# A change to a kernel

A Trainium2 kernel in raw Bass. Each change is traced through the code before it is run; then its result is given, and at the end why.

## The inputs

The reference program's inputs, by name, type and shape:

~~~text
L0_attn_x: float32 [2, 2048, 128]
L0_attn_W_in: float32 [642, 128]
L0_attn_conv_w: float32 [384, 1, 4]
L0_attn_conv_b: float32 [384]
L0_attn_A_log: float32 [2]
L0_attn_dt_bias: float32 [2]
L0_attn_D_skip: float32 [2]
L0_attn_W_out: float32 [128, 256]
L0_ffn_w_gate: float32 [128, 8]
L0_ffn_w_noise: float32 [128, 8]
L0_ffn_Wd: float32 [8, 128, 64]
L0_ffn_bd: float32 [8, 64]
L0_ffn_Wu: float32 [8, 64, 128]
L0_ffn_bu: float32 [8, 128]
L1_attn_W_q: float32 [128, 128]
L1_ffn_router_w: float32 [8, 128]
L1_ffn_w1: float32 [8, 512, 128]
L1_ffn_b1: float32 [8, 512]
L1_ffn_w2: float32 [8, 128, 512]
L1_ffn_b2: float32 [8, 128]
~~~

## The kernel

This version passes the check below. Parts that the changes do not touch are left out, as marked.

~~~python
from contextlib import ExitStack
import concourse.bass as bass
from concourse import mybir
F32 = mybir.dt.float32
F32R = mybir.dt.float32r
I32 = mybir.dt.int32
U32 = mybir.dt.uint32
ALU = mybir.AluOpType
ACT = mybir.ActivationFunctionType
AX = mybir.AxisListType
P = 128
TILE = 512
CH = TILE // P
NT = 8
NB = 2
NCHUNK = NT * CH
H = 2
N = 64
TAPS = 4
HIST = TAPS - 1
NE = 8
# ... lines 22 to 25 left out
T = NT // NB * TILE
TC = T // P
BLK = 512
NCAP = T // BLK
NBK = 2 * T // BLK + NE - 1
# ... lines 31 to 39 left out
class Steps:
    def __init__(self, sem, per):
        self.sem, self.per = sem, per
    def begin(self, t, k=0):
        self.base, self.k = t * self.per, k
    def inc(self, ins):
        ins.then_inc(self.sem, 1)
        self.k += 1
    def wait(self, eng, back=0):
        eng.wait_ge(self.sem, self.base + self.k - back)
    def then(self, eng, op, *args, **named):
        if self.k:
            self.wait(eng)
        self.inc(op(*args, **named))
    def end(self):
        assert self.k == self.per, (self.sem, self.k, self.per)
# ... lines 56 to 61 left out
def advance(part, n):
    for _ in range(n):
        next(part, None)
# ... lines 65 to 101 left out
    ((MOE, 11, 3), (SSD, 5, 1)),
    ((SSD, 6, 1),),
    (),
# ... lines 105 to 112 stand in the diff
        if i == 0:
            after_first()
def in_round(table, i, b, stages):
# ... lines 116 to 124 left out
def build_kernel(nc, x, xT, W_inT, conv_w, conv_b, A_log, dt_bias, D_skip, W_outT, w_gate, WdT, bd,
                 Wu, bu, Wq, router_wT, w1T, w2T, bias, const, sel, pad, out, wd, cs_d, xs_d, ys_d, yc_d, dc_d):
    ctx = ExitStack()
    with ctx:
        def sb(name, shape, dt=F32):
            return ctx.enter_context(nc.sbuf_tensor(name, shape, dt))
        def bank(name):
            return ctx.enter_context(nc.psum_tensor(name, [P, 512], F32))
        def sem(name):
            return ctx.enter_context(nc.semaphore(name))
# ... lines 135 to 175 left out
        BC = [sb(f"BC{b}", [P, TILE]) for b in range(NB)]
# ... lines 177 to 182 left out
        E = sb("E", [P, H, CH, P])
# ... lines 184 to 199 left out
        x2T = xT_sb
# ... lines 201 to 208 left out
        half = sb("half", [P, CH])
        route = [sb(f"ra{n}", s) for n, s in
                 (("lg", [P, CH, NE]), ("m1", [P, CH]), ("m2", [P, CH]), ("key", [P, CH, NE]),
                  ("kmax", [P, CH]), ("oh1", [P, CH, NE]), ("oh2", [P, CH, NE]),
                  ("d", [P, CH]), ("e2", [P, CH]), ("g", [P, CH, NE]), ("sum", [P, CH]))]
        g16 = sb("g16", [P, CH, 2, 2 * NE], F32R)
        gT = sb("gT", [4 * NE, TILE], F32R)
# ... lines 216 to 222 stand in the diff
        lg, key, gz, oh1, oh2, rank = (sb(f"rb{n}", [P, TC, NE]) for n in ("lg", "key", "gz", "oh1", "oh2", "rank"))
        m1, m2, km, dd, e2, den = (sb(f"rb{n}", [P, TC]) for n in ("m1", "m2", "km", "d", "e2", "den"))
        LEAD = TC // 2
        sumA, sumB, sumC = (sb(f"sum{n}", [P, LEAD + TC, NE]) for n in "ABC")
# ... lines 227 to 232 stand in the diff
        ej = sb("ej", [P, NBK])
        kb = [sb(f"kb{b}", [P, NBK]) for b in range(NB)]
# ... lines 235 to 239 left out
        RH, RU, RY, RD, LAG = 4, 3, 6, 8, 2
        ORDER = tuple(range(NT))
# ... lines 242 to 260 left out
        ps = [bank(f"ps{i}") for i in range(8)]
        ps4 = [p[:, :].rearrange("p (c q) -> p c q", c=CH) for p in ps]
        up_bank, down_bank = (0, 1, 3), (2, 6)
        LATE = NT - 2
# ... lines 265 to 280 left out
        s_tap = Steps(sem("s_tap"), 9)
# ... lines 282 to 292 left out
        s_state = Steps(sem("s_state"), CH * H)
        s_yd, s_yg = sem("s_yd"), sem("s_yg")
        s_ln = {k: (Steps(sem(f"s_{k}"), (2 if k == "ln4" else 1) + CH + (CH - 1)),
# ... lines 296 to 307 left out
        s_ra, s_raexp = Steps(sem("s_ra"), 19), sem("s_rae")
        s_pad, s_wst = sem("s_pad"), sem("s_wst")
        s_rwc = sem("s_rwc")
        s_KIp, s_Gr, s_KI = sem("s_KIp"), sem("s_Gr"), sem("s_KI")
# ... lines 312 to 318 stand in the diff
        s_wup, s_wdown = [sem(f"s_wup{b}") for b in range(2)], [sem(f"s_wdown{b}") for b in range(2)]
        s_did0, s_did, s_gdif, s_gsel = sem("s_did0"), sem("s_did"), sem("s_gdif"), sem("s_gsel")
# ... lines 321 to 325 left out
        s_off, s_cst = Steps(sem("s_off"), 5), sem("s_cst")
# ... lines 327 to 329 left out
        block = ctx.enter_context(nc.Block())
        def kept(n):
# ... lines 332 to 338 stand in the diff
            return pe.matmul(dst, a_lo, b_hi, start=False, stop=stop)
        @block.sync
        def _(sp_):
# ... lines 342 to 356 left out
            def keep(t):
                sp_.wait_ge(s_w, 2 * (t + 1))
                sp_.dma_start(wd[t, :, :], wst[:, :, :].rearrange("p k q -> p (k q)").bitcast(F32)).then_inc(s_wst, 16)
            def tile(t, b):
# ... lines 361 to 369 left out
                if t >= 1:
                    sp_.wait_ge(s_ln["ln1"][0].sem, s_ln["ln1"][0].per * (t - 1) + 1)
# ... lines 372 to 390 left out
            def load_x(n):
                b, j = divmod(n, NBK)
                if j == 0:
                    sp_.wait_ge(s_rb.sem, s_rb.per * b + R_SCHED)
                    sp_.wait_ge(s_scat, 16 * 2 * TC * (b + 1))
# ... lines 396 to 480 left out
        def ln_stats(dve, k, t, src):
            st = s_ln[k][0]
            sets = len(stats[k])
            bn, mv, _ = stats[k][t % sets]
# ... lines 485 to 491 left out
            for c in range(CH):
                st.wait(dve, back=CH - 1)
                ins = nc.vector.bn_aggr(mv[:, c, :], bn[:, c, :])
# ... lines 495 to 500 left out
        def ln_pool(pool, k, t):
            sets = len(stats[k])
            (_, mv, rstd), sh = stats[k][t % sets], shift[k][t % sets]
            L, r, per = nc.gpsimd, s_ln[k][2], 4
# ... lines 505 to 507 left out
            L.tensor_scalar(rstd[:], mv[:, :, 1], EPS, None, ALU.add).then_inc(r, 1)
            L.tensor_scalar(sh[:], mv[:, :, 0], -1.0, None, ALU.mult).then_inc(r, 1)
            pool.wait_ge(r, per * t + 1)
            L.tensor_tensor(rstd[:], rstd[:], half[:], ALU.pow).then_inc(r, 1)
            pool.wait_ge(r, per * t + 3)
            L.tensor_tensor(sh[:], sh[:], rstd[:], ALU.mult).then_inc(r, 1)
        def ln_act(act, k, t, x):
            act.wait_ge(s_ln[k][2], 4 * (t + 1))
            for c in range(CH):
                ins = nc.scalar.activation(x[:, c, :], x[:, c, :], ACT.Identity,
                                           scale=stats[k][t % len(stats[k])][2][:, c:c + 1],
                                           bias=shift[k][t % len(stats[k])][:, c:c + 1])
            ins.then_inc(s_norm[k], 1)
        def twice(v):
            return v.unsqueeze(2).to_broadcast([P, CH, 2, NE])
        def over_e(v, n=CH):
            return v[:, :].unsqueeze(2).to_broadcast([P, n, NE])
        def over_c(v, n=CH):
            return v.unsqueeze(1).to_broadcast([P, n, NE])
        def router_dve(dve, t, logits, emptied):
            st = s_ra
            lg, m1, m2, key, kmax, oh1, oh2, d, e2, g, tot = route
            V = nc.vector
            st.begin(t)
            V.tensor_copy(lg[:], logits).then_inc(emptied, 1)
# ... lines 533 to 558 left out
            st.then(dve, V.tensor_tensor, oh2[:], oh2[:], over_e(e2), ALU.mult)
            yield
            st.then(dve, V.tensor_tensor, g[:], oh1[:], oh2[:], ALU.add)
            yield
            st.then(dve, V.tensor_tensor, g[:], g[:], over_e(tot), ALU.mult)
# ... lines 564 to 566 left out
            st.then(dve, V.tensor_tensor, g16[:, :, :, NE:2 * NE], twice(g[:]), g16[:, :, :, 0:NE].bitcast(F32),
                    ALU.subtract)
            yield
            st.end()
# ... lines 571 to 581 stand in the diff
                st.then(dve, V.tensor_tensor, key[:], src[:], over_e(m, TC), ALU.is_equal)
                yield
                st.then(dve, V.tensor_tensor, key[:], key[:], over_c(rev, TC), ALU.mult)
                yield
                st.then(dve, V.tensor_reduce, at, key[:], AX.X, ALU.max)
                yield
                st.then(dve, V.tensor_tensor, oh[:], key[:], at.unsqueeze(2).to_broadcast([P, TC, NE]),
                        ALU.is_equal)
                yield
            yield from first_of(lg, m1, kmax, oh1)
            st.then(dve, V.scalar_tensor_tensor, out=gz[:], in0=oh1[:], scalar=-3.0e38, in1=lg[:],
                    op0=ALU.mult, op1=ALU.add)
            yield
# ... lines 595 to 616 stand in the diff
            yield
# ... lines 618 to 626 stand in the diff
            yield
            st.then(dve, V.tensor_copy, cumA[:, 4:], nb[:])
            yield
# ... lines 630 to 632 left out
            st.then(dve, V.tensor_tensor, base[:], cumB[:, 4:], nb[:], ALU.subtract)
            yield
            st.then(dve, V.tensor_scalar, base[:], base[:], float(BLK), -1.0, ALU.mult, ALU.add)
            yield
# ... lines 637 to 648 stand in the diff
            yield
            st.then(dve, V.tensor_reduce, ej[:], le[:], AX.X, ALU.add)
# ... lines 651 to 657 left out
            st.then(dve, V.tensor_tensor, le[:], ej[:, :].unsqueeze(2).to_broadcast([P, NBK, NE]),
                    ecol.unsqueeze(1).to_broadcast([P, NBK, NE]), ALU.is_equal)
# ... lines 660 to 666 left out
        def sorter_act(act, b):
            act.wait_ge(s_rb.sem, s_rb.per * b + R_EXP2)
            nc.scalar.activation(e2[:], dd[:], ACT.Exp).then_inc(s_rbexp, 1)
            act.wait_ge(s_rb.sem, s_rb.per * b + R_GZ)
            nc.scalar.activation(gz[:], gz[:], ACT.Exp).then_inc(s_rbexp, 1)
        @block.tensor
        def _(pe):
# ... lines 674 to 687 left out
            def ssd(t, b, k):
                if k < H:
# ... lines 690 to 695 left out
                    for c in range(CH):
                        mm = pe.transpose(ps4[3][:, c, :], xs[b][:, h, c * P:(c + 1) * P], ident)
                    mm.then_inc(s_ssd, 1)
                elif k == 2:
                    pe.wait_ge(s_xdt, 2 * t + 2)
                    for c in range(CH):
                        mm = pe.transpose(ps4[3][:, c, 0:N], BC[b][0:N, c * P:(c + 1) * P],
                                          ident[0:N, 0:N])
                    mm.then_inc(s_ssd, 1)
# ... lines 705 to 707 left out
                    if t >= 1:
                        pe.wait_ge(s_ln["ln1"][0].sem, s_ln["ln1"][0].per * (t - 1) + LN_RES)
                    for c in range(CH):
                        q = slice(c * P, (c + 1) * P)
                        mm = pe.matmul(ps4[4][:, c, :], BC[b][0:N, q], C0[b][:, q], start=True, stop=True)
                    mm.then_inc(s_ssd, 1)
                elif k < 5:
                    h = k - 3
                    pe.wait_ge(s_Bw, 2 * t + h + 1)
                    if h == 0:
                        if t == 0:
                            pe.wait_ge(s_p0["act"], 4)
                        if t >= 1:
                            pe.wait_ge(s_state.sem, s_state.per * t)
# ... lines 722 to 725 left out
                    for c in range(CH):
                        mm = pe.matmul(ps4[2][0:N, c, :], Bw[:, h, c, :], xdt[:, h, c, :],
                                       start=True, stop=True)
                    mm.then_inc(s_ssd, 1)
                elif k < 7:
# ... lines 731 to 744 left out
                    for c in range(CH):
                        mm = pe.matmul(ps4[5][:, c, :], state[b][:, h, c, :], Cs[:, h, c * P:(c + 1) * P],
                                       start=False, stop=c == CH - 1, skip_group_check=True)
                    mm.then_inc(s_ssd, 1)
                elif k == 7:
# ... lines 750 to 753 left out
                    for c in range(CH):
                        for h in range(H):
                            mm = pe.matmul(ps4[4][:, c, :], yg[b][:, h, c * P:(c + 1) * P],
# ... lines 757 to 759 left out
            def moe(t, b, k):
                if k == 1:
# ... lines 762 to 764 left out
                    for c in range(CH):
                        mm = pe.transpose(A4[:, c, :], x1[b][:, c, :], ident)
                    mm.then_inc(s_moe, 1)
                elif k == 2:
# ... lines 769 to 771 left out
                    for c in range(CH):
                        mm = pe.matmul(B[:, c * NE:(c + 1) * NE], x1T[:, c * P:(c + 1) * P], wgate_sb[:],
                                       start=True, stop=True)
                    mm.then_inc(s_moe, 1)
# ... lines 776 to 787 left out
                elif k == 6:
                    pe.wait_ge(s_ra.sem, s_ra.per * (t + 1))
                    pe.wait_ge(s_moeA, 6 * t + A_H2)
                    for c in range(CH):
                        mm = pe.transpose(A4[0:4 * NE, c, :], g16[:, c, :, :].rearrange("p k e -> p (k e)").bitcast(F32), ident)
                    mm.then_inc(s_moe, 1)
# ... lines 794 to 801 left out
                elif k in (9, 10):
# ... lines 803 to 806 left out
                    for c in (0, 1) if k == 9 else (2, 3):
# ... lines 808 to 810 left out
                        mm = pe.matmul(ps4[5][:, c, :], gT[:, q], bu_r[:], start=False, stop=True)
                    if k == 10:
                        mm.then_inc(s_moeO, 1)
            def tail(t, b, k):
                if k == 1:
                    pe.wait_ge(s_norm["ln2"], t + 1)
                    pe.wait_ge(s_ln["ln1"][0].sem, s_ln["ln1"][0].per * min(t + 2, NT))
                    pe.wait_ge(s_M, 2 * min(t + 3, NT))
                    pe.wait_ge(s_state.sem, s_state.per * min(t + 3, NT))
                    if t < LATE:
                        for c in range(CH):
                            mm = pe.transpose(ps4[4][:, c, :], x2[:, c, :], ident)
                        mm.then_inc(s_tail, 1)
                    for c in range(CH):
                        mm = pe.matmul(ps[2 if t < LATE else 5][:, 0:P], x2[:, c, :], x2[:, c, :], start=c == 0,
                                       stop=c == CH - 1)
                    mm.then_inc(s_tail, 1)
                    if t >= LATE:
                        pe.wait_ge(s_G, t + 1)
                        for c in range(CH):
                            mm = pe.transpose(ps4[5][:, c, :], x2[:, c, :], ident)
                        mm.then_inc(s_tail, 1)
            def attention(b, bank, part):
                if part == 0:
# ... lines 835 to 841 left out
                    pe.matmul(bank[:, 0:P], Wq_sb[:], G[b][:], start=True, stop=True)
                    pe.matmul(bank[:, P:P + NE], G[b][:], rwc[:], start=True, stop=True).then_inc(s_KIp, 1)
                else:
# ... lines 845 to 865 stand in the diff
                          start=False, stop=True)
                pe.matmul(bank[:, TC * NE:(TC + 1) * NE], ones, sumC[:, LEAD + TC - 1, :], start=True, stop=True
                          ).then_inc(s_rank, 1)
            def turn_x(n):
                pe.wait_ge(s_xg[n % 2], 16 * (n // 2 + 1))
                if n == 0:
                    pe.wait_ge(s_x2T, LATE)
                    pe.wait_ge(s_ln["ln1"][0].sem, s_ln["ln1"][0].per * NT)
# ... lines 874 to 876 left out
                for c in range(CH):
                    mm = pe.transpose(ps4[4][:, c, :], xg[n % 2][:, c, 0:P], ident)
                mm.then_inc(s_xt, 1)
            def turn_y(n):
# ... lines 881 to 885 left out
                for c in range(CH):
                    mm = pe.transpose(ps4[5][:, c, :], yT[n % 2][:, c * P:(c + 1) * P], ident)
                mm.then_inc(s_yt, 1)
            def up(q):
# ... lines 890 to 894 left out
                if q == 0:
                    pe.wait_ge(s_rb.sem, s_rb.per)
# ... lines 897 to 902 left out
            def down(q):
                n, f = divmod(q, FT)
                pe.wait_ge(s_hhi, q + 1)
                if f == 0:
                    pe.wait_ge(s_wdown[n % 2], 16 * (n // 2 + 1))
                    if n == 0:
                        pe.wait_ge(s_G, LATE)
                        pe.wait_ge(s_state.sem, s_state.per * NT)
# ... lines 911 to 919 left out
            def experts():
# ... lines 921 to 925 left out
                for q in range(last):
                    n, f = divmod(q, FT)
# ... lines 928 to 930 left out
                        turn_x(n + 2)
                    if q == QA:
# ... lines 933 to 953 stand in the diff
                    for f, *a in calls:
                        f(*a)
                    ahead(i, g)
            def time_steps():
                pe.wait_ge(s_in0, 16 * 6)
                for n in range(NCHUNK):
                    mm = pe.matmul(ps[7][:, n * H:(n + 1) * H], xT_sb[:, n // CH, (n % CH) * P:(n % CH + 1) * P],
                                   Win_sb[:, 640:642], start=True, stop=True)
                mm.then_inc(s_p0["pe"], 1)
# ... lines 963 to 967 left out
                pe.matmul(ps[5][:, 0:H * NCHUNK], ones, flat, start=True, stop=True).then_inc(s_p0["pe"], 1)
# ... lines 969 to 976 left out
        def _(act):
            S = nc.scalar
            def split(t, b, k):
# ... lines 980 to 986 left out
                if k == 0:
                    if t >= 1:
                        act.wait_ge(s_tap.sem, s_tap.per * t)
# ... lines 990 to 992 left out
            def front(t, b, k):
                if k < 3:
# ... lines 995 to 997 left out
                    S.activation(acc[:, k, :], ps[(b + k) % 2][:, :], ACT.Identity,
                                 scale=convw_sb[:, k, HIST:TAPS], bias=convb_sb[:, k:k + 1])
                    S.activation(raw[:, k, HIST:], ps[(b + k) % 2][:, :], ACT.Copy).then_inc(s_raw, 1)
# ... lines 1001 to 1011 left out
                if 2 <= k < 5:
                    i = k - 2
                    act.wait_ge(s_tap.sem, s_tap.per * t + (TAPS - 1) * (i + 1))
# ... lines 1015 to 1020 left out
                if k >= 5:
# ... lines 1022 to 1025 left out
                    S.activation(wst[:, 2 * (k - 5), :], wraw[:, k - 5, :], ACT.Copy).then_inc(s_whi, 1)
            def ssd(t, b, k):
                if k < H:
# ... lines 1029 to 1033 left out
                    for c in range(CH):
                        ins = S.activation(E[:, k, c, :], rows[b][:, c, k, :], ACT.Relu, scale=-1.0,
                                           bias=cur[b][:, c, k, K_CS:K_CS + 1])
                    ins.then_inc(s_cs, 1)
                    S.activation(Cs[:, k, :].rearrange("p (c q) -> p c q", c=CH), rows[b][0:N, :, k, :], ACT.Exp)
                    act.wait_ge(s_cs, 2 * t + k + 1)
                    S.activation(E[:, k, :, :], E[:, k, :, :], ACT.Exp, scale=-1.0).then_inc(s_exp, 1)
            A, B = ps[6], ps[7]
            def moe(t, b, k):
                if k == 0:
                    ln_act(act, "ln1", t, x1[b])
                elif k == 1:
# ... lines 1046 to 1049 left out
                    S.activation(x1T[:], A[:, :], ACT.Copy).then_inc(s_moeA, 1)
                    S.activation(x1T_hi[:], A[:, :], ACT.Copy).then_inc(s_x1hi, 1)
# ... lines 1052 to 1060 left out
                elif k == 6:
                    act.wait_ge(s_moe, 11 * t + E_GT)
                    S.activation(gT[:], A[0:4 * NE, :], ACT.Copy).then_inc(s_moeA, 1)
            def tail(t, b, k):
                if k == 0:
                    ln_act(act, "ln2", t, x2)
                else:
                    act.wait_ge(s_tail, 2 * t + (1 if t < LATE else 2))
                    S.activation(x2T[:, t, :], ps[4 if t < LATE else 5][:, :], ACT.Copy).then_inc(s_x2T, 1)
# ... lines 1070 to 1082 stand in the diff
                    ins = S.activation(x3[b][:, 2 * i + k, 0:P], xp[:, g % 4, k, 0:P], ACT.Identity,
                                       scale=rstd3[:, at], bias=shift3[:, at])
                ins.then_inc(s_ln3n, 1)
            def split_x(n):
# ... lines 1087 to 1091 left out
                S.activation(xe_hi[n % 2], ps[4][:, :], ACT.Copy).then_inc(s_xehi, 1)
# ... lines 1093 to 1099 left out
            def experts():
                split_x(0)
                split_x(1)
                for q in range(NB * NBK * FT):
                    n, f = divmod(q, FT)
                    b, j = divmod(n, NBK)
                    bank = ps[up_bank[q % RU]]
                    if f == 0 and j == 0:
                        act.wait_ge(s_rb.sem, s_rb.per * (b + 1))
# ... lines 1109 to 1112 left out
                    S.activation(h1[q % RH], bank[:, :], ACT.Relu, bias=bsel[b][:, j, f:f + 1]
# ... lines 1114 to 1116 left out
                    S.activation(h1_hi[q % RH], bank[:, :], ACT.Relu, bias=bsel[b][:, j, f:f + 1]
                                 ).then_inc(s_hhi, 1)
                    if f == 0 and n >= 1:
                        out_y(n - 1)
                    if f == 2 and n + 2 < NB * NBK:
# ... lines 1122 to 1128 stand in the diff
                        ln_act(act, "ln4", r, o_sb[r % 4])
                out_y(NB * NBK - 1)
# ... lines 1131 to 1137 stand in the diff
                if (i, g) == (NT, 6):
                    sorter_act(act, 0)
            def round_(i, b):
# ... lines 1141 to 1144 left out
            def time_steps():
                act.wait_ge(s_in0, 16 * 6)
                S.activation(expA[:], small_sb[:, 0, :], ACT.Exp).then_inc(s_p0["act"], 1)
                act.wait_ge(s_absv, 1)
                S.activation(sp[1][:], sp[1][:], ACT.Exp, scale=-1.0).then_inc(s_p0["act"], 1)
# ... lines 1150 to 1152 left out
                S.activation(cols[:, :, :, K_CS], ps6v, ACT.Copy).then_inc(s_p0["act"], 1)
                S.activation(cols[:, :, :, K_TOT], ps5v, ACT.Copy).then_inc(s_p0["act"], 1)
                act.wait_ge(s_p0["pe"], 3)
                S.activation(csT[:], ps[4][0:H * NCHUNK, P:2 * P], ACT.Copy).then_inc(s_csT, 1)
                act.wait_ge(s_p0["dve"], 2)
                S.activation(cols[:, :, :, K_REST], cols[:, :, :, K_REST], ACT.Exp).then_inc(s_p0["act"], 1)
                S.activation(cols[:, :, :, K_TOT], cols[:, :, :, K_TOT], ACT.Exp).then_inc(s_p0["act"], 1)
# ... lines 1160 to 1167 left out
        def _(dve):
# ... lines 1169 to 1220 left out
            def ssd(t, b, k):
# ... lines 1222 to 1273 left out
                elif k == 8:
# ... lines 1275 to 1278 left out
                    if t >= 2:
                        dve.wait_ge(s_moe, 11 * (t - 2) + E_XT)
                        dve.wait_ge(s_ln["ln2"][0].sem, s_ln["ln2"][0].per * (t - 2) + LN_RES)
# ... lines 1282 to 1326 left out
            def attention(b, bank):
                dve.wait_ge(s_KIp, 2 * b + 1)
                V.tensor_tensor(KR[b][:, 0:P], bank[:, 0:P], ident, ALU.add)
                V.tensor_copy(Gr[:], bank[:, P:P + NE]).then_inc(s_Gr, 1)
                yield
            def attention2(b, bank):
                dve.wait_ge(s_KIp, 2 * b + 2)
                V.tensor_tensor(KR[b][:, P:P + NE], bank[:, P + NE:P + 2 * NE], rwc[:], ALU.add
                                ).then_inc(s_KI, 1)
                yield
            def stats3(g):
                s_ln3.begin(g)
                dve.wait_ge(s_pev, g + 1)
                for k in range(2):
                    s_ln3.inc(V.bn_stats(bn3[:, 2 * g + k, :], xp[:, g % 4, k, 0:P]))
                    yield
                for k in range(2):
                    s_ln3.wait(dve, back=1)
                    ins = V.bn_aggr(mv3[:, 2 * g + k, :], bn3[:, 2 * g + k, :])
                    if k == 0:
                        s_ln3.inc(ins)
                    else:
# ... lines 1349 to 1370 stand in the diff
            def dest(n):
                b, j = divmod(n, NBK)
                dve.wait_ge(s_xg[n % 2], 16 * (n // 2 + 1))
                dve.wait_ge(s_rb.sem, s_rb.per * (b + 1))
# ... lines 1375 to 1409 left out
            def finish(u):
                b, i = divmod(u, NT // NB)
# ... lines 1412 to 1417 left out
                st.inc(V.tensor_tensor(o, y[:, 0, :, :], x3[b][:, CH * i:CH * (i + 1), 0:P], ALU.add))
                yield
                st.wait(dve)
                st.inc(V.tensor_tensor(o, o, y[:, 1, :, :], ALU.add))
# ... lines 1422 to 1428 stand in the diff
                    weave(dest(n))
                for q in range(NB * NBK * FT):
                    n, f = divmod(q, FT)
                    i = q % RH
                    dve.wait_ge(s_hhi, q + 1)
                    V.tensor_tensor(h1_lo[i], h1[i], h1_hi[i].bitcast(F32), ALU.subtract
# ... lines 1435 to 1440 left out
                    if q == QA:
                        weave(attention(1, ps[7]))
                    if q == QA + 1:
# ... lines 1444 to 1450 stand in the diff
                    if n in SUM_AT:
                        if f == 0:
# ... lines 1453 to 1459 stand in the diff
                if (i, g) == (NT, 0):
                    yield from attention2(0, ps[0])
# ... lines 1462 to 1471 stand in the diff
                for g, calls in enumerate(in_round(DVE_ROUND, i, b, (None, front, ssd, moe, tail))):
                    urgent = [({front: FRONT, ssd: SSD, moe: MOE, tail: TAIL}[f], a[-1]) in URGENT
# ... lines 1474 to 1476 left out
            def time_steps():
# ... lines 1478 to 1481 left out
                do(V.tensor_tensor(bu_lo[:], bu_sb[:], bu_hi[:].bitcast(F32), ALU.subtract))
# ... lines 1483 to 1485 left out
                V.memset(half[:], -0.5).then_inc(s_prep, 1)
# ... lines 1487 to 1525 left out
        def _(pool):
            L = nc.gpsimd
# ... lines 1528 to 1533 left out
            def decays(t, b):
# ... lines 1535 to 1537 left out
                if t >= 2:
                    pool.wait_ge(s_exp, 2 * (t - 1))
                    pool.wait_ge(s_state.sem, s_state.per * (t - 1))
                L.tensor_copy(cur[b][:], cols[:, CH * t:CH * (t + 1), :, :]).then_inc(s_cur, 1)
            def parts(src, hi, lo, hisem, losem, n):
                L.tensor_copy(hi, src).then_inc(hisem, 1)
                pool.wait_ge(hisem, n)
                L.tensor_tensor(lo, src, hi.bitcast(F32), ALU.subtract).then_inc(losem, 1)
            def front(t, b, k):
# ... lines 1547 to 1549 left out
                elif k >= 5:
                    pool.wait_ge(s_whi, 2 * t + k - 4)
                    L.tensor_tensor(wst[:, 2 * (k - 5) + 1, :], wraw[:, k - 5, :],
                                    wst[:, 2 * (k - 5), :].bitcast(F32), ALU.subtract).then_inc(s_w, 1)
            def ssd(t, b, k):
                if k < H:
# ... lines 1556 to 1561 left out
                    L.tensor_tensor(Cs[:, h, :], C0[b][:], Cs[:, h, :], ALU.mult).then_inc(s_Cs, 1)
# ... lines 1563 to 1570 left out
            def moe(t, b, k):
                if k == 1:
# ... lines 1573 to 1575 left out
                    L.tensor_tensor(x1T_lo[:], x1T[:], x1T_hi[:].bitcast(F32), ALU.subtract
                                    ).then_inc(s_x1lo, 1)
                elif k == 11:
                    ln_pool(pool, "ln2", t)
            def between():
# ... lines 1581 to 1605 stand in the diff
                    pool.wait_ge(s_ln3n, TC // 2 * (b + 1))
                    pool.wait_ge(s_rb.sem, s_rb.per * b + R_POS)
                for i in range(lo, hi):
                    c, k = divmod(i, 2)
                    L.indirect_dma_start(xs_d[b][:, :], bass.IndirectOffsetOnAxis(ap=pos[b][:, k, c:c + 1], axis=0),
                                         x3[b][:, c, :], None).then_inc(s_scat, 16)
            def put_c(m):
                pool.wait_ge(s_yc[m % 4], 32 * (m // 4 + 1))
                for c in range(CH):
                    L.indirect_dma_start(ys_d[1][:, :], bass.IndirectOffsetOnAxis(ap=dc[m % 4][:, c:c + 1], axis=0),
                                         yc[m % 4][:, c, :], None).then_inc(s_ysc[m % 4], 16)
            def get_y(lo, hi):
# ... lines 1618 to 1620 left out
                for i in range(lo, hi):
                    u, at = divmod(i, 2 * CH)
                    k, c = divmod(at, CH)
                    at = CH * u + c
                    L.indirect_dma_start(yl[u][:, k, c, :], None, ys_d[0],
# ... lines 1626 to 1633 stand in the diff
                get_y(3 * 2 * CH, 4 * 2 * CH)
                for u in range(1, NT // NB):
                    ln_pool(pool, "ln4", u)
                for m in range(UNITS):
                    put_c(m)
                for u in range(NT // NB, NT):
# ... lines 1640 to 1648 stand in the diff
                for g, calls in enumerate(in_round(POOL_ROUND, i, b, (split, front, ssd, moe, None))):
                    for f, *a in calls:
# ... lines 1651 to 1727 left out
~~~

## The check

Each version is built for the chip and then run in the instruction-level simulator with its race detector on. The run must end, and the outputs must be finite and agree with the reference within bounds. A version can fail by a data race, a semaphore race, a deadlock, NaN or inf, wrong values, a read of memory that it has not written, or a refusal by the build. The simulator fills memory that was never written with NaN and refuses most reads of bytes that still belong to an earlier tile.

## Change 1, to the kernel above

~~~diff
--- before.py
+++ after.py
@@ -105,8 +105,8 @@
 )
 URGENT = ((MOE, 11), (SSD, 0), (SSD, 1), (SSD, 2), (SSD, 3), (SSD, 4), (SSD, 5), (SSD, 6), (TAIL, 1))
 QA = 0
-PREP = tuple(QA + 2 + (3 * i + 1) // 2 for i in range(NCHUNK // 4))
-QS = PREP[-1] + 5
+PREP = tuple(QA + i for i in (3, 4, 5, 9, 10, 11, 12, 13))
+QS = QA
 def rounds(do, after_first):
     for i in range(NT + 3):
         do(i, i % 2)
@@ -216,7 +216,7 @@
         Gr = sb("Gr", [P, NE])
         rwc = sb("rwc", [P, NE])
         KR = [sb(f"KR{b}", [P, P + NE]) for b in range(NB)]
-        xp = sb("xp", [P, 4, 2, P + NE])
+        xp = sb("xp", [P, 4, 2, P])
         bn3, mv3 = sb("bn3", [P, NB * TC, 6]), sb("mv3", [P, NB * TC, 2])
         rstd3, shift3 = sb("rstd3", [P, NB * TC]), sb("shift3", [P, NB * TC])
         x3 = [sb(f"x3{b}", [P, TC, ROW]) for b in range(NB)]
@@ -227,6 +227,7 @@
         pos = [sb(f"pos{b}", [P, 2, TC], U32) for b in range(NB)]
         posf = sb("posf", [P, 2, TC])
         full = sb("full", [P, NE, NCAP])
+        count = sb("count", [P, NE])
         nb, base = sb("nb", [P, NE]), sb("base", [P, NE])
         cumA, cumB = sb("cumA", [P, 4 + NE]), sb("cumB", [P, 4 + NE])
         le = sb("le", [P, NBK, NE])
@@ -312,7 +313,7 @@
         s_pre, s_pev = sem("s_pre"), sem("s_pev")
         s_ln3, s_ln3v, s_ln3r, s_ln3n = Steps(sem("s_ln3"), 3), sem("s_ln3v"), sem("s_ln3r"), sem("s_ln3n")
         s_lg = sem("s_lg")
-        s_rb, s_rbexp = Steps(sem("s_rb"), 45), sem("s_rbe")
+        s_rb, s_rbexp = Steps(sem("s_rb"), 49), sem("s_rbe")
         s_rank = sem("s_rank")
         s_scat = sem("s_scat")
         s_xg = [sem(f"s_xg{b}") for b in range(2)]
@@ -332,7 +333,7 @@
             if n < NBK:
                 return s_yst[n % RY], 16 * (n // RY + 1)
             return s_cst, 32 * (n - NBK + 1)
-        R_EXP2, R_GZ, R_SUM, R_POS, R_SCHED = 12, 13, 23, 37, 42
+        R_SUM, R_RANK, R_EXP2, R_GZ, R_POS, R_SCHED = 17, 29, 35, 36, 41, 46
         def mm3(pe, dst, a_hi, a_lo, b_hi, b_lo, start=True, stop=True):
             pe.matmul(dst, a_hi, b_hi, start=start, stop=False)
             pe.matmul(dst, a_hi, b_lo, start=False, stop=False)
@@ -571,11 +572,13 @@
         def router_act(act, t):
             act.wait_ge(s_ra.sem, s_ra.per * t + 12)
             nc.scalar.activation(route[8][:], route[7][:], ACT.Exp).then_inc(s_raexp, 1)
-        def sorter_dve(dve, b, psr):
+        def sorter_dve(dve, b, psl, psr):
             st, V = s_rb, nc.vector
             st.begin(b)
-            dve.wait_ge(s_lg, TC // 2 * (b + 1))
-            st.inc(V.tensor_reduce(m1[:], lg[:], AX.X, ALU.max))
+            dve.wait_ge(s_lg, b + 1)
+            st.inc(V.tensor_copy(lg[:], psl[:, 0:TC * NE].rearrange("p (c e) -> p c e", c=TC)))
+            yield
+            st.then(dve, V.tensor_reduce, m1[:], lg[:], AX.X, ALU.max)
             yield
             kmax = x3[b][:, :, P]
             def first_of(src, m, at, oh):
@@ -595,22 +598,6 @@
             st.then(dve, V.tensor_reduce, m2[:], gz[:], AX.X, ALU.max)
             yield
             yield from first_of(gz, m2, km[:, :], oh2)
-            st.then(dve, V.tensor_tensor, dd[:], m2[:], m1[:], ALU.subtract)
-            yield
-            st.then(dve, V.tensor_tensor, gz[:], lg[:], over_e(m1, TC), ALU.subtract)
-            yield
-            dve.wait_ge(s_rbexp, 2 * (b + 1))
-            st.then(dve, V.tensor_reduce, den[:], gz[:], AX.X, ALU.add)
-            yield
-            st.then(dve, V.scalar_tensor_tensor, out=den[:], in0=den[:], scalar=1e-9, in1=e2[:],
-                    op0=ALU.mult, op1=ALU.add)
-            yield
-            st.then(dve, V.tensor_scalar, den[:], den[:], 1.0, None, ALU.add)
-            yield
-            st.then(dve, V.reciprocal, x3[b][:, :, P + 2], den[:])
-            yield
-            st.then(dve, V.tensor_tensor, x3[b][:, :, P + 3], e2[:], x3[b][:, :, P + 2], ALU.mult)
-            yield
             def shifted(v, n):
                 return v[:, LEAD - n:LEAD + TC - n, :]
             st.then(dve, V.tensor_tensor, shifted(sumA, 0), oh1[:], oh2[:], ALU.add)
@@ -618,9 +605,14 @@
             for src, dst, n in ((sumA, sumB, 1), (sumB, sumC, 2), (sumC, sumB, 4), (sumB, sumC, 8)):
                 st.then(dve, V.tensor_tensor, shifted(dst, 0), shifted(src, 0), shifted(src, n), ALU.add)
                 yield
+            st.then(dve, V.tensor_tensor, dd[:], m2[:], m1[:], ALU.subtract)
+            yield
+            st.then(dve, V.tensor_tensor, gz[:], lg[:], over_e(m1, TC), ALU.subtract)
+            yield
             dve.wait_ge(s_rank, b + 1)
-            count = psr[:, TC * NE:(TC + 1) * NE]
-            st.then(dve, V.tensor_tensor, full[:], count.unsqueeze(2).to_broadcast([P, NE, NCAP]),
+            st.then(dve, V.tensor_copy, count[:], psr[:, TC * NE:(TC + 1) * NE])
+            yield
+            st.then(dve, V.tensor_tensor, full[:], count[:, :].unsqueeze(2).to_broadcast([P, NE, NCAP]),
                     steps.unsqueeze(1).to_broadcast([P, NE, NCAP]), ALU.is_gt)
             yield
             st.then(dve, V.tensor_reduce, nb[:], full[:], AX.X, ALU.add)
@@ -637,12 +629,30 @@
             st.then(dve, V.tensor_tensor, rank[:], psr[:, 0:TC * NE].rearrange("p (c e) -> p c e", c=TC),
                     over_c(base[:, :], TC), ALU.add)
             yield
-            for k, oh, tmp in ((0, oh1, key), (1, oh2, gz)):
-                st.then(dve, V.tensor_tensor, tmp[:], oh[:], rank[:], ALU.mult)
-                yield
-                st.then(dve, V.tensor_reduce, posf[:, k, :], tmp[:], AX.X, ALU.add)
+            for k, oh in ((0, oh1), (1, oh2)):
+                st.then(dve, V.tensor_tensor, key[:], oh[:], rank[:], ALU.mult)
+                yield
+                st.then(dve, V.tensor_reduce, posf[:, k, :], key[:], AX.X, ALU.add)
                 yield
             st.then(dve, V.tensor_copy, pos[b][:], posf[:])
+            yield
+            scale = rstd3[:, TC * b:TC * (b + 1)]
+            dve.wait_ge(s_ln3r, 4 * TC // 4 * (b + 1))
+            st.then(dve, V.tensor_tensor, dd[:], dd[:], scale, ALU.mult)
+            yield
+            st.then(dve, V.tensor_tensor, gz[:], gz[:], scale.unsqueeze(2).to_broadcast([P, TC, NE]), ALU.mult)
+            yield
+            dve.wait_ge(s_rbexp, 2 * (b + 1))
+            st.then(dve, V.tensor_reduce, den[:], gz[:], AX.X, ALU.add)
+            yield
+            st.then(dve, V.scalar_tensor_tensor, out=den[:], in0=den[:], scalar=1e-9, in1=e2[:],
+                    op0=ALU.mult, op1=ALU.add)
+            yield
+            st.then(dve, V.tensor_scalar, den[:], den[:], 1.0, None, ALU.add)
+            yield
+            st.then(dve, V.reciprocal, x3[b][:, :, P + 2], den[:])
+            yield
+            st.then(dve, V.tensor_tensor, x3[b][:, :, P + 3], e2[:], x3[b][:, :, P + 2], ALU.mult)
             yield
             st.then(dve, V.tensor_tensor, le[:], jcol.unsqueeze(2).to_broadcast([P, NBK, NE]),
                     cumB[:, 4:].unsqueeze(1).to_broadcast([P, NBK, NE]), ALU.is_ge)
@@ -845,21 +855,32 @@
                     pe.wait_ge(s_Gr, b + 1)
                     pe.matmul(bank[:, P + NE:P + 2 * NE], Wq_sb[:], Gr[:], start=True, stop=True
                               ).then_inc(s_KIp, 1)
+            def logits(b, bank):
+                pe.wait_ge(s_KI, b + 1)
+                for c in range(TC):
+                    u = NT // NB * b + c // CH
+                    mm = pe.matmul(bank[:, c * NE:(c + 1) * NE],
+                                   x2T[:, u, (c % CH) * P:(c % CH + 1) * P], KR[b][:, P:P + NE], start=True, stop=True)
+                mm.then_inc(s_lg, 1)
             def half(g, bank, lag):
                 b, i = divmod(g, TC // 2)
-                if i < lag:
+                if i < 2:
                     pe.wait_ge(s_KI, b + 1)
-                else:
+                if i >= lag:
                     pe.wait_ge(s_pev, g + 1 - lag)
+                if i == (1, 0)[b]:
+                    pe.wait_ge(s_rb.sem, s_rb.per * b + 1)
+                if b == 1 and i == 3:
+                    pe.wait_ge(s_rb.sem, s_rb.per + R_RANK)
                 for k in range(2):
                     c = 2 * i + k
                     u = NT // NB * b + c // CH
-                    mm = pe.matmul(bank[:, k * (P + NE):(k + 1) * (P + NE)],
-                                   x2T[:, u, (c % CH) * P:(c % CH + 1) * P], KR[b][:], start=True, stop=True)
+                    mm = pe.matmul(bank[:, k * P:(k + 1) * P],
+                                   x2T[:, u, (c % CH) * P:(c % CH + 1) * P], KR[b][:, 0:P], start=True, stop=True)
                 mm.then_inc(s_pre, 1)
             def ranks(b, bank):
                 pe.wait_ge(s_rb.sem, s_rb.per * b + R_SUM)
-                pe.wait_ge(s_pev, TC // 2 * (b + 1))
+                pe.wait_ge(s_pev, TC // 2 * (b + 1) if b == 0 else TC // 2 + 3)
                 rows = bank[:, 0:TC * NE]
                 pe.matmul(rows, tri, sumA[:, LEAD:, :].rearrange("p c e -> p (c e)"), start=True, stop=False)
                 pe.matmul(rows, ones, sumC[:, LEAD - 1:LEAD + TC - 1, :].rearrange("p c e -> p (c e)"),
@@ -933,21 +954,25 @@
                         attention(1, ps[7], 0)
                     if q == QA + 1:
                         attention(1, ps[7], 1)
+                    if q == QA + 2:
+                        logits(1, ps[7])
                     if q in PREP:
                         half(TC // 2 + PREP.index(q), ps[7], 1)
                     down(q)
                     if f == 2 and n > 0:
                         turn_y(n - 1)
-                    if q == QS + 5:
+                    if q == QS + 6:
                         ranks(1, ps[7])
                 turn_y(NB * NBK - 1)
             def ahead(i, g):
                 if (i, g) in ((NT - 1, 6), (NT - 1, 7)):
                     attention(0, ps[0], g - 6)
+                if (i, g) == (NT, 0):
+                    logits(0, ps[0])
                 if i == NT and g < 4:
                     for k in (0, 1):
-                        half(2 * g + k, ps[k], 2)
-                if (i, g) == (NT, 7):
+                        half(2 * g + k, ps[1 - k], 2)
+                if (i, g) == (NT, 4):
                     ranks(0, ps[0])
             def round_(i, b):
                 for g, calls in enumerate(in_round(PE_ROUND, i, b, (None, front, ssd, moe, tail))):
@@ -1070,13 +1095,12 @@
             def keep(g, bank):
                 act.wait_ge(s_pre, g + 1)
                 if g >= 4:
-                    act.wait_ge(s_lg, g - 3)
                     act.wait_ge(s_ln3n, g - 3)
-                S.activation(xp[:, g % 4, :, :], bank[:, 0:2 * (P + NE)].rearrange("p (k q) -> p k q", k=2),
+                S.activation(xp[:, g % 4, :, :], bank[:, 0:2 * P].rearrange("p (k q) -> p k q", k=2),
                              ACT.Copy).then_inc(s_pev, 1)
             def norm(g):
                 b, i = divmod(g, TC // 2)
-                act.wait_ge(s_ln3r, 4 * (g + 1))
+                act.wait_ge(s_ln3r, 4 * (g // 2 + 1))
                 act.wait_ge(s_pev, g + 1)
                 for k in range(2):
                     at = slice(2 * g + k, 2 * g + k + 1)
@@ -1122,7 +1146,7 @@
                         split_x(n + 2)
                     if q in PREP:
                         keep(TC // 2 + PREP.index(q), ps[7])
-                    if q == QS + 2:
+                    if q == QS + 17:
                         sorter_act(act, 1)
                     if n - 2 in SUM_AT and f == 2:
                         r = TURN[SUM_AT[n - 2]]
@@ -1131,7 +1155,7 @@
             def ahead(i, g):
                 if i == NT and g < 4:
                     for k in (0, 1):
-                        keep(2 * g + k, ps[k])
+                        keep(2 * g + k, ps[1 - k])
                 if i == NT and 1 <= g < 5:
                     for k in (0, 1):
                         norm(2 * (g - 1) + k)
@@ -1349,22 +1373,13 @@
                         ins.then_inc(s_ln3v, 1)
                     yield
                 s_ln3.end()
-            def logits3(g):
-                i = g % (TC // 2)
-                dve.wait_ge(s_ln3r, 4 * (g + 1))
-                dve.wait_ge(s_pev, g + 1)
-                V.tensor_tensor(lg[:, 2 * i:2 * i + 2, :], xp[:, g % 4, :, P:P + NE],
-                                rstd3[:, 2 * g:2 * g + 2].unsqueeze(2).to_broadcast([P, 2, NE]), ALU.mult
-                                ).then_inc(s_lg, 1)
-                yield
             def places():
-                count = ps[7][:, TC * NE:(TC + 1) * NE]
                 s_off.begin(0)
                 s_off.inc(V.scalar_tensor_tensor(out=le[:], in0=jcol.unsqueeze(2).to_broadcast([P, NBK, NE]), scalar=float(BLK),
                                                  in1=base[:, :].unsqueeze(1).to_broadcast([P, NBK, NE]), op0=ALU.mult,
                                                  op1=ALU.subtract))
                 s_off.then(dve, V.tensor_scalar, le[:], le[:], -1.0, 0.0, ALU.add, ALU.max)
-                s_off.then(dve, V.tensor_tensor, le[:], le[:], count.unsqueeze(1).to_broadcast([P, NBK, NE]), ALU.min)
+                s_off.then(dve, V.tensor_tensor, le[:], le[:], count[:, :].unsqueeze(1).to_broadcast([P, NBK, NE]), ALU.min)
                 s_off.then(dve, V.tensor_reduce, ej[:], le[:], AX.X, ALU.add)
                 s_off.then(dve, V.tensor_copy, place[:], ej[:])
                 s_off.end()
@@ -1422,7 +1437,7 @@
                 yield
                 yield from ln_stats(dve, "ln4", r, o)
             def experts():
-                sort = sorter_dve(dve, 1, ps[7])
+                sort = sorter_dve(dve, 1, ps[7], ps[7])
                 done = None
                 for n in range(2):
                     low_x(n)
@@ -1444,7 +1459,7 @@
                         weave(attention2(1, ps[7]))
                     if q - 1 in PREP:
                         weave(stats3(TC // 2 + PREP.index(q - 1)))
-                    advance(sort, {0: 7, 1: 6, 3: 4, 4: 6, 6: 4, 7: 4, 8: 4, 9: 4, 10: 4, 11: 4}.get(q - QS, 0))
+                    advance(sort, {3: 6, 4: 6, 5: 5, 7: 12, 8: 5, 16: 2, 17: 5, 18: 4, 19: 4}.get(q - QS, 0))
                     if q == FT * NBK // 2:
                         dve.wait_ge(s_rb.sem, 2 * s_rb.per)
                         places()
@@ -1453,7 +1468,7 @@
                             done = finish(SUM_AT[n])
                         advance(done, (0, 2, 4, 4)[f])
                 take_y(NB * NBK - 1)
-            sort0 = sorter_dve(dve, 0, ps[0])
+            sort0 = sorter_dve(dve, 0, ps[0], ps[0])
             def ahead(i, g):
                 if (i, g) == (NT - 1, 7):
                     yield from attention(0, ps[0])
@@ -1462,10 +1477,7 @@
                 if i == NT and 1 <= g < 5:
                     for k in (0, 1):
                         yield from stats3(2 * (g - 1) + k)
-                if i == NT and 2 <= g < 6:
-                    for k in (0, 1):
-                        yield from logits3(2 * (g - 2) + k)
-                for _ in range({(NT, 6): 13, (NT, 7): 10, (NT + 1, 0): 14, (NT + 1, 1): 9, (NT + 1, 2): 2}.get((i, g), 0)):
+                for _ in range({(NT, 1): 5, (NT, 2): 6, (NT, 3): 6, (NT, 5): 12, (NT, 6): 7, (NT, 7): 5, (NT + 1, 2): 5, (NT + 1, 3): 3}.get((i, g), 0)):
                     next(sort0, None)
                     yield
             def round_(i, b):
@@ -1581,25 +1593,22 @@
                 pool.wait_ge(s_in, 16 * 10)
                 parts(Wd_sb, Wd_hi[:], Wd_lo[:], s_wd0, s_wd, 1)
                 decays(0, 0)
-            def norm3(g):
-                b, i = divmod(g, TC // 2)
-                at = slice(2 * g, 2 * g + 2)
-                pool.wait_ge(s_ln3v, g + 1)
+            def norm3(v):
+                at, b = slice(4 * v, 4 * v + 4), 4 * v // TC
+                pool.wait_ge(s_ln3v, 2 * (v + 1))
                 L.tensor_scalar(rstd3[:, at], mv3[:, at, 1], EPS, None, ALU.add).then_inc(s_ln3r, 1)
                 L.tensor_scalar(shift3[:, at], mv3[:, at, 0], -1.0, None, ALU.mult).then_inc(s_ln3r, 1)
-                pool.wait_ge(s_ln3r, 4 * g + 1)
-                L.tensor_tensor(rstd3[:, at], rstd3[:, at], half[:, 0:2], ALU.pow).then_inc(s_ln3r, 1)
-                pool.wait_ge(s_ln3r, 4 * g + 3)
+                pool.wait_ge(s_ln3r, 4 * v + 1)
+                L.tensor_tensor(rstd3[:, at], rstd3[:, at], half[:, 0:4], ALU.pow).then_inc(s_ln3r, 1)
+                pool.wait_ge(s_ln3r, 4 * v + 3)
                 L.tensor_tensor(shift3[:, at], shift3[:, at], rstd3[:, at], ALU.mult).then_inc(s_ln3r, 1)
                 if b == 1:
-                    pool.wait_ge(s_ln3r, 4 * (g + 1))
-                    L.tensor_tensor(lg[:, 2 * i:2 * i + 2, :], xp[:, g % 4, :, P:P + NE],
-                                    rstd3[:, at].unsqueeze(2).to_broadcast([P, 2, NE]), ALU.mult).then_inc(s_lg, 1)
-                    for k in range(2):
-                        c = slice(2 * g + k, 2 * g + k + 1)
-                        ins = L.tensor_scalar(x3[b][:, 2 * i + k, 0:P], xp[:, g % 4, k, 0:P], rstd3[:, c], shift3[:, c],
-                                              ALU.mult, ALU.add)
-                    ins.then_inc(s_ln3n, 1)
+                    pool.wait_ge(s_ln3r, 4 * (v + 1))
+                    for c in range(4 * v, 4 * v + 4):
+                        ins = L.tensor_scalar(x3[b][:, c - TC, 0:P], xp[:, c // 2 % 4, c % 2, :], rstd3[:, c:c + 1],
+                                              shift3[:, c:c + 1], ALU.mult, ALU.add)
+                        if c % 2:
+                            ins.then_inc(s_ln3n, 1)
             def scatter(b, lo, hi):
                 if lo == 0:
                     pool.wait_ge(s_pad, 16 * 4 * (b + 1))
@@ -1626,8 +1635,8 @@
                                          bass.IndirectOffsetOnAxis(ap=pos[0][:, k, at:at + 1], axis=0)
                                          ).then_inc(s_yget[u], 16)
             def experts():
-                for g in range(TC // 2):
-                    norm3(TC // 2 + g)
+                for v in range(TC // 4):
+                    norm3(TC // 4 + v)
                 scatter(1, 0, 2 * TC)
                 get_y(0, 3 * 2 * CH)
                 ln_pool(pool, "ln4", 0)
@@ -1640,9 +1649,8 @@
                     ln_pool(pool, "ln4", TURN[u])
             def ahead(i, g):
                 if i == NT and 1 <= g < 5:
-                    for k in (0, 1):
-                        norm3(2 * (g - 1) + k)
-                at = {(NT, 7): (0, 5), (NT + 1, 1): (5, 11), (NT + 1, 3): (11, 15), (NT + 1, 6): (15, 32)}.get((i, g))
+                    norm3(g - 1)
+                at = {(NT, 7): (0, 8), (NT + 1, 1): (8, 13), (NT + 1, 3): (13, 17), (NT + 1, 6): (17, 32)}.get((i, g))
                 if at:
                     scatter(0, *at)
             def round_(i, b):
~~~

### Trace

1. Hunks in order.
   - PREP becomes (3,4,5,9,10,11,12,13) and QS becomes 0.
   - xp loses its NE logit columns. `count` [P, NE] is new in SBUF.
   - s_rb goes from 45 to 49 steps, and the R_ constants are renumbered.
   - sorter_dve takes `psl`. It starts with a PSUM copy into lg, copies count out of PSUM, and does the rstd3 scaling and the denominators after pos.
   - PE gets `logits` (16 matmuls into columns 0:128, s_lg). `half` gains s_rb waits and writes 2*P columns. `ranks` has a new s_pev wait.
   - PE schedules: logits(1) at QA+2, ranks(1) at QS+6. For b=0, logits(0) is at (NT,0), halves go to ps[1-k], ranks(0) is at (NT,4).
   - ACT: keep loses its s_lg wait, norm uses `g // 2`, keep uses ps[1-k], and sorter_act(1) moves to QS+17.
   - DVE: logits3 is removed, places reads `count`, and the sort advances are rescheduled.
   - Pool: norm3 handles four chunks per call, and the scatter ranges move.

2. Sizes: T = 2048, TC = 16, NBK = 15. xp shrinks by 4*2*8*4 = 256 bytes a partition and count adds 32, so space falls. `half[:, 0:4]` fits [P, CH] with CH = 4. `psl[:, 0:128]` lies inside a 512-column bank. The DVE copy has a single PSUM input, so the Trainium skill's limit of one PSUM tensor input for VectorE (PSUM page) holds. Pool's norm3 operands are all SBUF. Nothing here invites a build refusal.

3. Step constants. The new sorter counts copy 1, m1 2, first_of 3-6, gz 7, m2 8, first_of 9-12, sumA 13, and four prefix sums to 17 = R_SUM. Then dd 18, gz 19, count 20, full 21, nb 22, cumA 23.
   - The omitted lines must hold three steps, since the old version goes from cumA 26 to its base steps and ends at pos 37. That gives 26, then base 27 and 28, and rank 29 = R_RANK.
   - Four product/reduce steps reach 33, pos is 34, dd*scale 35 = R_EXP2, gz*scale 36 = R_GZ, den 37-39, reciprocal 40, product 41 = R_POS.
   - The unchanged rest was 5 to R_SCHED and 8 to the end, giving 46 and 49. The constants agree.

4. Advances. Batch 0: 5+6+6+12+7+5+5+3 = 49. Batch 1: 6+6+5+12+5+2+5+4+4 = 49. Both reach the 49th step if every step has one yield, as all printed ones do.

5. PSUM bank ps[0], batch 0. attention(0) writes columns 0:272 of ps[0]. DVE reads them in attention and attention2, and attention2's increment gives s_KI = 1. `logits` begins `pe.wait_ge(s_KI, b + 1)`, so its write to 0:128 follows those reads. half(0) now takes ps[1] and half(1) takes ps[0]. Could half(1) overwrite logits that DVE has not copied? The line `if i == (1, 0)[b]: pe.wait_ge(s_rb.sem, s_rb.per * b + 1)` makes half(1) wait for s_rb >= 1, the sorter's first step. That closes the overwrite, but adds a PE wait on DVE.

6. Is that wait satisfiable? The PE order at (NT,0) is logits(0), half(0, ps[1]), half(1, ps[0]). half(1) has i = 1, b = 0: it waits s_KI >= 1 and s_rb >= 1, then issues matmuls that raise s_pre to 2.
   - ACT at (NT,0) runs keep(0), then keep(1). keep(1) starts `act.wait_ge(s_pre, g + 1)`, so it needs s_pre >= 2. Only then does s_pev reach 2.
   - DVE's `ahead` at (NT,0) runs only attention2. At (NT,1) its `ahead` first runs `yield from stats3(2 * (g - 1) + k)` for k = 0 and 1, that is stats3(0) and stats3(1). After both it runs `next(sort0, None)` five times.
   - stats3(1) starts `dve.wait_ge(s_pev, g + 1)`, so it needs s_pev >= 2.

   The first sort0 step, `st.inc(V.tensor_copy(lg[:], psl...` which raises s_rb to 1, therefore stands behind stats3(1) in DVE's own stream.

7. Can anything break the chain? The omitted round_ code may interleave `ahead` with other generators, but `ahead` is one generator: its body is emitted in written order, so stats3(1)'s wait precedes the first sort0 step under any interleaving. In the printed code sort0 is advanced only there, and s_rb is incremented only through `st` in sorter_dve. s_pev is incremented only in keep. The batch-0 table has no entry for (NT,0).

   The cycle is: DVE's stats3(1) waits for s_pev = 2, ACT's keep(1) waits for s_pre = 2, PE's half(1) waits for s_rb = 1, and s_rb = 1 sits later on DVE. The Trainium skill (architecture page) gives each engine its own instruction stream, so a blocked wait on DVE is not passed by later DVE work. The cycle has no exit.

8. Did the old order avoid it? There half(1) needed only s_KI, and sort0 began at (NT,6), after all stats3 calls. The new wait on s_rb is what ties PE to the sorter.

9. Batch 1, for comparison. logits(1) is issued at q=2. half(8) at q=3 waits s_rb >= 50. DVE advances the sorter six steps at q=3, and stats3(8) runs at q=4, after it; the order there is right. ranks(1) at q=6 needs R_SUM = 17, and advances at 3, 4, 5 give 17; it needs s_pev >= 11, and keeps 8, 9, 10 at q = 3, 4, 5 give 11. half(11) at q=9 needs 49+29, and 17+12 is reached at q=7. These waits close.

10. Pool, batch 1. v = 4..7 waits s_ln3v >= 2*(v+1), and v=7 needs 16, given by stats3(15) at q=14. The scaling at q=16 needs s_ln3r >= 32, reached after v=7. keep(12) needs s_ln3n >= 9; v=4 raises it to 10 from stats 8 and 9. keep(11) needs 8, which batch 0 supplies. No cycle here.

11. Other reads. places now reads `count` in SBUF, written at sorter step 20 and waited through `2 * s_rb.per`. rstd3 is read after `s_ln3r` >= 16*(b+1), which covers batch b. Both close.

12. Any fault met before the hang? At (NT,0) the new accesses are logits into ps[0], ordered by s_KI, and half(0) into ps[1], which like the earlier half(1) there waits s_KI. The last users of ps[1] are in omitted lines, so nothing is claimed about them. The certain fault on every schedule is the cycle in step 7: batch 0's first sorter copy is placed behind a statistics step that depends on it. The forecast is that the run stops with PE, ACT and DVE waiting on one another around (NT,1).

Verdict before the run: it deadlocks (chance of passing: 4 in 100).

### Result

The version deadlocked.

~~~text
DeadlockException: Deadlock detected!
simulate(): machine quiescent with 54 timeline(s) still parked — deadlock:
  core 0 I-170: parked on SemWait { wait: SyncWait { sync_type: semaphore, id: 145, ant_name: Some("s_ln1"), wait_mode: sem_ge_imm, wait_value: Some(49), wait_reg: None }, receive_overhead_ns: 0 }
  core 0 I-2485: parked on SemWait { wait: SyncWait { sync_type: semaphore, id: 181, ant_name: Some("s_rb"), wait_mode: sem_ge_imm, wait_value: Some(1), wait_reg: None }, receive_overhead_ns: 29 }
  core 0 I-5105: parked on SemWait { wait: SyncWait { sync_type: semaphore, id: 174, ant_name: Some("s_pre"), wait_mode: sem_ge_imm, wait_value: Some(2), wait_reg: None }, receive_overhead_ns: 8 }
[cut]
~~~

## Trying a fix

Steps 6 and 7 found it: `s_rb` >= 1 is `half(1)`'s wait and `s_pre` >= 2 is `keep(1)`'s; DVE's line is cut. Starting the statistics pipeline one group later puts `sort0`'s copy first, without stalling DVE on same-group `logits(0)`.

~~~diff
--- before.py
+++ after.py
@@ -970,7 +970,7 @@
                 if (i, g) == (NT, 0):
                     logits(0, ps[0])
-                if i == NT and g < 4:
+                if i == NT and 1 <= g < 5:
                     for k in (0, 1):
-                        half(2 * g + k, ps[1 - k], 2)
+                        half(2 * (g - 1) + k, ps[1 - k], 2)
                 if (i, g) == (NT, 4):
                     ranks(0, ps[0])
@@ -1154,10 +1154,10 @@
                 out_y(NB * NBK - 1)
             def ahead(i, g):
-                if i == NT and g < 4:
-                    for k in (0, 1):
-                        keep(2 * g + k, ps[1 - k])
                 if i == NT and 1 <= g < 5:
                     for k in (0, 1):
-                        norm(2 * (g - 1) + k)
+                        keep(2 * (g - 1) + k, ps[1 - k])
+                if i == NT and 2 <= g < 6:
+                    for k in (0, 1):
+                        norm(2 * (g - 2) + k)
                 if (i, g) == (NT, 6):
                     sorter_act(act, 0)
@@ -1475,7 +1475,7 @@
                 if (i, g) == (NT, 0):
                     yield from attention2(0, ps[0])
-                if i == NT and 1 <= g < 5:
+                if i == NT and 2 <= g < 6:
                     for k in (0, 1):
-                        yield from stats3(2 * (g - 1) + k)
+                        yield from stats3(2 * (g - 2) + k)
                 for _ in range({(NT, 1): 5, (NT, 2): 6, (NT, 3): 6, (NT, 5): 12, (NT, 6): 7, (NT, 7): 5, (NT + 1, 2): 5, (NT + 1, 3): 3}.get((i, g), 0)):
                     next(sort0, None)
@@ -1649,6 +1649,6 @@
                     ln_pool(pool, "ln4", TURN[u])
             def ahead(i, g):
-                if i == NT and 1 <= g < 5:
-                    norm3(g - 1)
+                if i == NT and 2 <= g < 6:
+                    norm3(g - 2)
                 at = {(NT, 7): (0, 8), (NT + 1, 1): (8, 13), (NT + 1, 3): (13, 17), (NT + 1, 6): (17, 32)}.get((i, g))
                 if at:
~~~

DVE now copies the logits at (NT, 1), PE issues `half(1)` in that group, and `stats3(1)` follows at (NT, 2). The last halves and keeps fall at (NT, 4), where `ranks(0)` waits for `s_pev` >= 8. The last `norm3` falls at (NT, 5), before the scaling at (NT, 6) needs `s_ln3r` >= 16. Step counts stay at 49. A left-out round call that ties ACT's group 4 to PE's group 5 could still block; that seems unlikely. Chance of passing: 80 in 100.

The patched version passed the check.

The run confirms the cure: `sort0`'s copy keeps its protection in `half` and now has no `stats3` ahead of it. The patched version was not run on a chip. The halves, keeps, norms and statistics of batch 0 now stand one group later than in the change, and `ranks(0)` waits for the last `keep` of its own group, (NT, 4). The remark on a left-out round call was a guess that the run did not bear out. Batch 1 needs no such mend. The four edits were not tested singly.

## Why change 1 failed

The deciding rule comes from the code: each stream meets its waits in written order, so a wait cannot be met by an increment that stands behind it in a chain leading back to itself. The architecture page gives every engine its own instruction stream joined only by semaphores, so a chip would hang as well (not run). Before the change the logits went to xp with each half, and keep's `act.wait_ge(s_lg, g - 3)` protected them from reuse.

The trace in hindsight. The forecast was right, and steps 6 and 7 decided it. The message confirms the PE and ACT waits; DVE's line is cut.

One detail is false, though the verdict does not rest on it: step 5 says attention(0) writes columns 0:272 of ps[0], but its printed matmuls end at column P + 2 * NE = 144; 272 columns is what the old `half` wrote. Step 3 infers three steps from left-out lines, and step 4 rests on that count; the patched version keeps both sort tables and passes, which agrees with 49. Step 7 needs only that DVE's `ahead`, whose printed body yields, is one generator; the code that drives it is left out. The passing run met no fault in the batch 1 waits that steps 9 and 10 closed.

To carry over. When a new wait makes one engine depend on a step of another engine, check that this step stands, in the other engine's stream, before any wait that needs, directly or through further engines, what the waiting engine does after the new wait. Where a table advances a generator, the table decides that place.
